# A change to a kernel

A Trainium2 kernel in raw Bass. Each change is traced through the code before it is run; then its result is given, and at the end why.

## The inputs

From the reference program:

~~~python
kernel_name = 'mk_cond_resid_d1_seqx_r2_324d77'
_drawn_inputs = setup_inputs
def setup_inputs(seed: int=0):
    np.random.seed(seed)
    _w = jnp.asarray
    def _rec_inputs():
        import jax
        import jax.numpy as jnp
        _rk = jax.random.key(seed)
        x = 7.22e-05 + 1 * jax.random.normal(jax.random.fold_in(_rk, 1), (16, 512, 1024), jnp.float32)
        _lenS = 512 - jax.random.randint(jax.random.fold_in(_rk, 7), (16,), 0, max(1, 512 // 4) + 1, jnp.int32)
        _lenS2 = 512 - jax.random.randint(jax.random.fold_in(_rk, 8), (16,), 0, max(1, 512 // 4) + 1, jnp.int32)
        cond_2048 = jax.random.bernoulli(jax.random.fold_in(_rk, 11), 0.5063, (16, 1024)).astype(jnp.float32)
        return (x, cond_2048)
    x, cond_2048 = _rec_inputs()
    def _L0_cond_setup():
        import jax, jax.numpy as jnp
        import numpy as np
        NH = 8
        NEG = -1e+30
        key = jax.random.key(seed)
        k1, k2, k3, k4 = jax.random.split(key, 4)
        B, D, T = (4, 512, 1024)
        x = jax.random.normal(k1, (B, D, T), dtype=jnp.float32)
        mask = jax.random.randint(k2, (B, T), 0, 2).astype(jnp.float32)
        lim = float(np.sqrt(6.0 / (D + D)))
        Wq = jax.random.uniform(k3, (D, D), dtype=jnp.float32, minval=-lim, maxval=lim)
        Wo = jax.random.uniform(k4, (D, D), dtype=jnp.float32, minval=-lim, maxval=lim)
        return {'x': x, 'mask': mask, 'Wq': Wq, 'Wo': Wo}
    _L0_cond_all = _L0_cond_setup()
    _L0_cond_in = {k: v for k, v in _L0_cond_all.items() if k in ('Wq', 'Wo')}
    del _L0_cond_all
    return {'x': x, 'cond_2048': cond_2048, 'L0_cond_Wq': _L0_cond_in['Wq'], 'L0_cond_Wo': _L0_cond_in['Wo']}
def setup_inputs(seed=0):
    import zlib
    import numpy as np
    out = dict(_drawn_inputs(seed))
    spreads = {}
    factors = {}
    for name, (base, spread) in spreads.items():
        noise = np.random.default_rng([zlib.crc32(name.encode()), seed]).standard_normal(out[name].shape)
        drawn = base * np.exp(spread * noise) if base else spread * noise
        out[name] = jnp.asarray(drawn.astype(out[name].dtype))
    for name, factor in factors.items():
        out[name] = (out[name] * factor).astype(out[name].dtype)
    return out
~~~

## The kernel

This version passes the check below. Parts that the changes do not touch are left out, as marked.

~~~python
from contextlib import ExitStack
import concourse.bass as bass
from concourse import mybir
P = 128
F32 = mybir.dt.float32
F32R = mybir.dt.float32r
BF16 = mybir.dt.bfloat16
F16 = mybir.dt.float16
I32 = mybir.dt.int32
ALU = mybir.AluOpType
ACT = mybir.ActivationFunctionType
AX = mybir.AxisListType
HEADS = 8
DK = 64
PAIRS = HEADS // 2
NEG = -1e30
# ... lines 17 to 44 stand in the diff
class Form:
    def __init__(self, name, NT, R, T, NP, NA, split):
        self.name, self.NT, self.R, self.T = name, NT, R, T
        self.C = NT * R
        self.H = self.C // 2
        self.NTALL = -(-T // R)
        self.RL = T - R * (self.NTALL - 1)
        self.NTAIL = self.NTALL - NT
        self.NB = 3 if split else 2
        self.NP, self.NA = NP, NA
        self.split = split
        self.values_at = {2: [(1, k) for k in range(NT)]} if split else \
            {k: [(0, k - 1) if k else (1, NT - 1)] for k in range(NT)}
    def rows(self, k):
        return self.RL if k == self.NTALL - 1 else self.R
def misc_jobs(form, has_prev, has_next):
    NT = form.NT
    table = {(h, k): [] for h in range(HEADS) for k in range(NT)}
    def whole(part, name, arg, at):
        table[at].append((part, name, arg, None))
    def in_chunks(name, arg, first, last):
        if first == last:
            table[first] += [(0, name, arg, (0, 1)), (1, name, arg, (2, 3))]
        else:
# ... lines 69 to 78 stand in the diff
        if has_next:
            for k, (h, at, part) in enumerate(XT_STEPS):
                whole(part, "xT", k, (h, at))
            whole(XBAR_STEP[2], "xbar", 0, XBAR_STEP[:2])
        for h in range(HEADS):
            if h > 0 or has_prev:
                whole(1, "L", h - 1, (h, 2))
            if h < HEADS - 1 or has_next:
                whole(1, "mT", h + 1, (h, MT_AT))
        for jobs in table.values():
# ... lines 89 to 97 left out
        for k, at in enumerate(FULL_OUT_AT):
            in_chunks("out", k, at, at)
    for at, pair in zip(FULL_PROJ_AT, FULL_PROJ):
        if at < (4, 0) or has_next:
            in_chunks("proj", pair, at, at)
    if has_next:
        for k in range(NT):
            whole(1, "xT", k, (3, k))
        whole(0, "xbar", 0, (7, 1))
        in_chunks("w", 0, (7, 3), (7, 3))
    for h in range(HEADS - 1 + has_next):
        whole(1, "mT", h + 1, (h, MT_AT))
# ... lines 110 to 116 stand in the diff
    if form.split:
        for i in range(NTAIL):
# ... lines 119 to 134 stand in the diff
    if has_prev:
        for i, at in enumerate(scatters):
# ... lines 137 to 145 stand in the diff
def vector_jobs(form, has_prev, has_next):
    table = {(h, k, a): [] for h in range(HEADS) for k in range(form.NT) for a in range(2)}
    for h in range(HEADS):
        if h > 0 or has_prev:
            for quarter, at in enumerate(RECIPROCAL_AT if form.split else [(2, 1), (3, 0), (3, 1), (4, 0)]):
                table[(h, *at)].append(("reciprocal", quarter))
            for half, at in enumerate(SCALE_AT if form.split else [(4, 1), (4, 1)]):
                table[(h, *at)].append(("scale", half))
    if form.split:
# ... lines 155 to 166 stand in the diff
            + [("V", (0, 0), 0), ("V", (0, 1), 0), ("proj", (1, 0), 0), ("proj", (1, 1), 0)]
            + [("proj", (2, 0), 0), ("mT", 0, 0), ("xbar", 0, -1), ("w", 0, -1)])
def tail_jobs(form):
    return [("L", -1, 0)] + [("out", k, 0) for k in range(form.NT)]
def with_banks(form):
    def bankless(name):
        return form.split and name == "mT"
    def give(job, back, at, two_back):
        name, arg = job
# ... lines 176 to 180 left out
        for name, arg, back in jobs:
# ... lines 182 to 186 left out
        for step, jobs in table.items():
# ... lines 188 to 198 left out
    front, at, end = give_list(front_jobs(form), 0, [None, None])
    first, at, end = give_table(tables[0], at, end)
    start = at
    mid, at, same_end = give_table(tables[1], at, one_later(end))
    assert same_end == end and (at - start) % 2 == 0
    last, at, end = give_table(tables[2], at, one_later(end))
    tail, _, _ = give_list(tail_jobs(form), at, one_later(end))
    return front, first, mid, last, tail
def at_least(eng, sem, value):
    if not isinstance(value, int) or value > 0:
        eng.wait_ge(sem, value)
def wait_alone(eng, sem, value, passed):
    if not isinstance(value, int) or value > 0:
        eng.wait_ge(sem, value)
        eng.sem_inc(passed, 1)
def attention_kernel(nc, x_rows, mask_t, wq, wqT, woT, out_rows, B, T, D):
    KD = D // P
    TT = T // P
    forms = [Form("small", 5, 108, T, 8, 2, True), Form("middle", 5, 116, T, 7, 2, True),
             Form("full", 8, 128, T, 2, 1, False)]
    SCALE = float(DK) ** -0.5
    with ExitStack() as ctx:
        def sb(name, shape, dt, stack=ctx):
            return stack.enter_context(nc.sbuf_tensor(name, shape, dt))
        def psum(name, shape, dt):
            return ctx.enter_context(nc.psum_tensor(name, shape, dt))
        def sem(name):
            return ctx.enter_context(nc.semaphore(name))
        ST = [psum(f"scores{i}", [P, 512], F32) for i in range(3)]
        MX = [psum(f"max_scores{i}", [P, 512], F32) for i in range(2)]
# ... lines 229 to 235 stand in the diff
        meanT = sb("meanT", [P, P], F32)
        n_all = sb("n_all", [P, B], F32)
        n_max = sb("n_max", [P, 1], F32)
        n_max_i = sb("n_max_i", [P, 1], I32)
        pos = sb("pos", [P, TT, B], F32)
        tokid = sb("tokid", [P, TT, B], F32)
        sems = {n: sem(n) for n in (
            "loaded mask_loaded consts_made iotas_made consts_cast mask_cast counted pos_step pos_done g_made g_kept "
            "place_step onehots_made perm_made idx_made jidx_made ops_cleared").split()}
        loaded, mask_loaded, consts_made, iotas_made, consts_cast, mask_cast, counted, pos_step, pos_done, g_made, \
            g_kept, place_step, onehots_made, perm_made, idx_made, jidx_made, ops_cleared = sems.values()
        s_ready, mx_ready, pv_done = sem("s_ready"), sem("mx_ready"), sem("pv_done")
        xT_ready, xbar_ready, w_ready = sem("xT_ready"), sem("xbar_ready"), sem("w_ready")
        proj_ready, v_ready, mT_ready = sem("proj_ready"), sem("v_ready"), sem("mT_ready")
        l_ready, out_ready = sem("l_ready"), sem("out_ready")
        exp_done, xT_kept, hi_done, v_kept = sem("exp_done"), sem("xT_kept"), sem("hi_done"), sem("v_kept")
# ... lines 252 to 258 stand in the diff
        pacc_step, tail_added = sem("pacc_step"), sem("tail_added")
        sp_passed, pool_passed = sem("sp_passed"), sem("pool_passed")
        dup = [sem(f"dup{i}") for i in range(SLOTS)]
        mrow_put = [sem(f"mrow_put{i}") for i in range(2)]
# ... lines 263 to 268 stand in the diff
        ones_b = sb("ones_b", [P, P], BF16, start)
        cnt = sb("cnt", [P, TT, B], F32, start)
        behind = sb("behind", [P, TT, B], F32, start)
        tokid_i = sb("tokid_i", [P, TT, B], I32, start)
        start.close()
        tensors = [{} for _ in forms]
        for f, t in zip(forms, tensors):
            own = ExitStack()
            def keep(name, shape, dt, stack=own, t=t, f=f):
                t[name] = sb(f"{f.name}_{name}", shape, dt, stack)
            keep("xg", [P, f.NB, f.NT, D], F32)
            if f.NTAIL:
                keep("xtail", [P, f.NTAIL, D], F32)
# ... lines 282 to 290 stand in the diff
            t["tileno"] = sb(f"{f.name}_tileno", [P, f.NTALL], F32, tables)
            t["tileno_i"] = sb(f"{f.name}_tileno_i", [P, f.NTALL], I32, tables)
            t["rowno"] = sb(f"{f.name}_rowno", [P, f.R], F32, tables)
            t["rowno_i"] = sb(f"{f.name}_rowno_i", [P, f.R], I32, tables)
            t["jidx_i"] = sb(f"{f.name}_jidx_i", [P, f.NTALL], I32, tables)
            t["boff_i"] = sb(f"{f.name}_boff_i", [P, B, f.NTALL], I32, tables)
            t["boff"] = sb(f"{f.name}_boff", [P, B, f.NTALL], F32, tables)
            t["hot_tile_f"] = sb(f"{f.name}_hot_tile_f", [P, TT, B, f.NTALL], F32, tables)
            t["hot_tile"] = sb(f"{f.name}_hot_tile", [P, TT, B, f.NTALL], F16, tables)
            t["hot_row"] = sb(f"{f.name}_hot_row", [P, TT, B, f.R], F16, tables)
# ... lines 301 to 333 left out
        def tokens(f, t, b, k):
            return t["xg"][:f.R, b % f.NB, k, :] if k < f.NT else t["xtail"][:f.rows(k), k - f.NT, :]
# ... lines 336 to 355 left out
        def _(sp):
# ... lines 357 to 359 left out
            def body(f, t, plan):
                NT, R = f.NT, f.R
                def copy_operands(s, h):
                    slot, r0, stage = h % SLOTS, DK * (h % 2), (h // 2) % 2
# ... lines 364 to 367 left out
                    for op, half, src in ((OPA, 0, hi), (OPA, 1, lo), (OPB, 0, hi), (OPB, 1, hi), (OPY, 0, hi),
                                          (OPX, 0, lo)):
                        sp.dma_start(t["ops"][DK * half:DK * half + DK, slot, op, :].bitcast(F32),
                                     src.bitcast(F32)).then_inc(dup[slot], 16)
# ... lines 372 to 390 left out
        def _(pool):
            nc.gpsimd.memset(ident[:], 0.0).then_inc(consts_made, 1)
# ... lines 393 to 403 left out
            def body(f, t, plan):
                NT, R, NTALL, NTAIL = f.NT, f.R, f.NTALL, f.NTAIL
                nc.gpsimd.iota(t["tileno_i"][:], pattern=[[1, NTALL]], base=0, channel_multiplier=0).then_inc(iotas_made, 1)
                nc.gpsimd.iota(t["rowno_i"][:], pattern=[[1, R]], base=0, channel_multiplier=0).then_inc(iotas_made, 1)
                nc.gpsimd.iota(t["jidx_i"][:], pattern=[[R, NTALL]], base=0, channel_multiplier=1).then_inc(iotas_made, 1)
                nc.gpsimd.iota(t["boff_i"][:], pattern=[[T, B], [0, NTALL]], base=0, channel_multiplier=0).then_inc(iotas_made, 1)
                def gather(b, k):
                    at_least(pool, scattered[k], 16 * (b + 1 - (f.NB if k < NT else 1)))
                    r = f.rows(k)
                    nc.gpsimd.indirect_dma_start(
                        out=tokens(f, t, b, k), out_offset=None, in_=x_rows,
                        in_offset=bass.IndirectOffsetOnAxis(ap=t["idx"][:r, b, k:k + 1], axis=0),
                    ).then_inc(gathered[k], 16)
                def scatter(b, k):
                    if k < NT:
                        wait_alone(pool, out_done, NT * b + k + 1, pool_passed)
                    else:
                        wait_alone(pool, tail_added, NTAIL * b + k - NT + 1, pool_passed)
                    r = f.rows(k)
                    nc.gpsimd.indirect_dma_start(
                        out=out_rows, in_=tokens(f, t, b, k), in_offset=None,
                        out_offset=bass.IndirectOffsetOnAxis(ap=t["idx"][:r, b, k:k + 1], axis=0),
                    ).then_inc(scattered[k], 16)
                def add_w(b, par, i):
                    if i == 0:
                        at_least(pool, w_kept, b + 1)
# ... lines 430 to 449 stand in the diff
                    else:
                        pool.wait_ge(xsum_step, (NTALL - 1) * b + k - 1)
                        other = acc[:r]
                    nc.gpsimd.tensor_tensor(acc[:r], other, tokens(f, t, b, k), ALU.add).then_inc(xsum_step, 1)
                def add_tile(s, h, k):
# ... lines 455 to 461 left out
                    pool.wait_ge(exp_done, 2 * (NT * s + k) + 2)
                    nc.gpsimd.tensor_tensor(acc, other, t["Pt"][:R, p0], ALU.add).then_inc(pacc_step, 1)
                pool.wait_ge(idx_made, 1)
                for k in range(NTALL):
                    gather(0, k)
                if f.split:
                    for i, (w, name) in enumerate(((wqT_sb, "wqT"), (woT_sb, "woT"))):
# ... lines 469 to 472 left out
                if f.split:
                    pool.wait_ge(wlo_done, 2)
                nc.gpsimd.memset(t["ops"][DK:P, :, OPX, :].bitcast(F32), 0.0).then_inc(ops_cleared, 1)
# ... lines 476 to 489 stand in the diff
                    for i in range(NTALL):
                        pool.wait_ge(scattered[i], 16 * B)
                run_batches(pool, f, plan, batch, tail)
            fitting_form(pool, body)
        @block.scalar
        def _(act):
            act.wait_ge(consts_made, 8)
            def body(f, t, plan):
                NT, R, C, H = f.NT, f.R, f.C, f.H
# ... lines 499 to 502 left out
                for k in range(KD):
                    act.wait_ge(g_made, k + 1)
                    nc.scalar.copy(G[:, k, :], MB[k % 2][:, 0:D]).then_inc(g_kept, 1)
                def job(name, arg, bank, b, par):
                    if name == "xT":
                        act.wait_ge(xT_ready, NT * (b + 1) + arg + 1)
                        at_least(act, proj_ready, 2 * PAIRS * (b + 1))
                        nc.scalar.copy(t["xcT"][:, :, R * arg:R * arg + R],
                                       MB[bank][:, 0:KD * R].rearrange("p (c r) -> p c r", c=KD)).then_inc(xT_kept, 1)
                        if arg + f.NA < NT:
                            zero_masked(b + 1, arg + f.NA)
                    elif name == "xbar":
                        act.wait_ge(xbar_ready, b + 2)
                        at_least(act, w_ready, b + 1)
                        nc.scalar.copy(t["xbarT"][:].rearrange("p k n -> p (k n)"), MB[bank][:, 0:KD * P]).then_inc(xbar_kept, 1)
                    elif name == "w":
                        act.wait_ge(w_ready, b + 2)
                        at_least(act, out_done, NT * b)
                        at_least(act, tail_added, f.NTAIL * b)
                        nc.scalar.copy(t["w"][:, 1 - par, :], MB[bank][:, 0:D]).then_inc(w_kept, 1)
                    elif name == "proj":
                        g, half = arg
                        p = PAIRS * b + g
                        act.wait_ge(proj_ready, 2 * p + half + 1)
                        at_least(act, lo_done, 2 * p - 2)
                        at_least(act, dup[(2 * g) % SLOTS], 96 * (2 * b + g // 2))
                        at_least(act, dup[(2 * g + 1) % SLOTS], 96 * (2 * b + g // 2))
                        at_least(act, v_ready, 2 * p - 2)
                        cols = slice(half * H, half * H + H)
                        nc.scalar.copy(t["H"][:, g % 2, cols], MB[bank][:, 0:H]).then_inc(hi_done, 1)
                    elif name == "V":
                        g, part = arg
                        p = PAIRS * b + g
                        n = min(4, NT - 4 * part)
                        act.wait_ge(v_ready, 2 * p + part + 1)
                        at_least(act, pv_done, NT * (2 * p - 2))
                        nc.scalar.copy(t["V"][:R, g % 2, 4 * part:4 * part + n, :],
                                       MB[bank][:R, 0:n * P].rearrange("r (k c) -> r k c", k=n)).then_inc(v_kept, 1)
                def keep_sums(s, bank):
                    act.wait_ge(l_ready, s + 1)
                    at_least(act, ctx_done, s)
                    nc.scalar.activation(t["rsum"][:], MB[bank][:, 0:H], ACT.Identity,
                                         bias=tiny[:, 0:1]).then_inc(rsum_done, 1)
                def max_row(h, b, s, bank):
                    act.wait_ge(mT_ready, s + 1)
                    at_least(act, mrow_put[h % 2], 16 * ((HEADS // 2) * b + h // 2))
                    row = CT[:NT, H:H + R] if f.split else MB[bank][:NT, 0:R]
                    nc.scalar.copy(t["mrow"][:, h % 2, :], row).then_inc(mrow_done, 1)
                def keep_ctx(s, h):
                    act.wait_ge(pv_done, NT * (s + 1))
                    at_least(act, ctx_done, s)
                    nc.scalar.copy(t["ctxraw"][:], CT[:, 0:H]).then_inc(ct_kept, 1)
                def ctx_high(b, pair):
                    act.wait_ge(ctx_done, HEADS * b + 2 * pair + 2)
                    at_least(act, out_ready, NT * b)
# ... lines 558 to 568 stand in the diff
                    if name == "mT":
                        max_row(0, 0, 0, bank)
                    else:
                        job(name, arg, bank, 0 if name in ("proj", "V") else -1, 1)
                def batch(b, par, table, has_prev, has_next):
                    for h in range(HEADS):
                        s = HEADS * b + h
                        for k in range(NT):
# ... lines 577 to 584 stand in the diff
                                ko, so = ko + NT, so - 1
                            at_least(act, pacc_step, (NT - 1) * so + max(ko, 1))
                            for half in range(2):
# ... lines 588 to 594 stand in the diff
                                    continue
                                if name == "L":
                                    keep_sums(s - 1, bank)
                                elif name == "mT":
                                    max_row(arg, b, s + 1, bank)
                                else:
                                    job(name, arg, bank, b, par)
                            if f.split and (h, k) in CTX_HIGH_AT:
                                pair = CTX_HIGH_AT[h, k]
# ... lines 604 to 618 left out
        def _(dve):
# ... lines 620 to 624 left out
            nc.vector.tensor_copy(identR[:], ident[:]).then_inc(consts_cast, 1)
            dve.wait_ge(counted, 1)
            nc.vector.tensor_copy(cnt[:].rearrange("p t b -> p (t b)"), ST[0][:, 0:TT * B]).then_inc(pos_step, 1)
            nc.vector.tensor_copy(n_all[:], ST[1][:, 0:B]).then_inc(pos_step, 1)
            dve.wait_ge(pos_step, 3)
            nc.vector.tensor_tensor(behind[:], tokid[:], cnt[:], ALU.subtract).then_inc(pos_step, 1)
            nc.vector.tensor_reduce(n_max[:], n_all[:], AX.X, ALU.max).then_inc(pos_step, 1)
            dve.wait_ge(pos_step, 5)
            nc.vector.tensor_tensor(behind[:], behind[:], n_all[:].unsqueeze(1).to_broadcast([P, TT, B]),
                                    ALU.add).then_inc(pos_step, 1)
# ... lines 635 to 639 left out
            nc.vector.tensor_tensor(cnt[:], cnt[:], mask_f[:], ALU.mult).then_inc(pos_step, 1)
            dve.wait_ge(pos_step, 8)
            nc.vector.tensor_tensor(pos[:], cnt[:], behind[:], ALU.add).then_inc(pos_done, 1)
            def body(f, t, plan):
                NT, R, C, H, NTALL = f.NT, f.R, f.C, f.H, f.NTALL
# ... lines 645 to 648 left out
                nc.vector.tensor_copy(t["jidx"][:], t["jidx_i"][:]).then_inc(jidx_made, 1)
                nc.vector.tensor_copy(t["boff"][:], t["boff_i"][:]).then_inc(place_step, 1)
                nc.vector.tensor_scalar(t["jh"][:], pos[:], float(R), None, ALU.is_ge).then_inc(place_step, 1)
                chain = 4
                for i in range(2, NTALL):
                    dve.wait_ge(place_step, chain)
                    nc.vector.scalar_tensor_tensor(out=t["jh"][:], in0=pos[:], scalar=float(R * i), in1=t["jh"][:],
                                                   op0=ALU.is_ge, op1=ALU.add).then_inc(place_step, 1)
                    chain += 1
                dve.wait_ge(place_step, chain)
                nc.vector.scalar_tensor_tensor(out=t["jl"][:], in0=t["jh"][:], scalar=-float(R), in1=pos[:],
                                               op0=ALU.mult, op1=ALU.add).then_inc(place_step, 1)
# ... lines 661 to 667 left out
                nc.vector.tensor_tensor(t["hot_tile"][:].rearrange("p t b i -> p (t b) i"), hot_f, flat(tokid),
                                        ALU.mult).then_inc(onehots_made, 1)
                nc.vector.tensor_tensor(t["hot_row"][:, :, 0], t["rowno"][:].unsqueeze(1).to_broadcast([P, TT, R]),
                                        t["jl"][:, :, 0].unsqueeze(2).to_broadcast([P, TT, R]),
                                        ALU.is_equal).then_inc(onehots_made, 1)
                for tt in range(TT):
                    nc.vector.tensor_tensor(t["hot_row"][:, tt, 1:], t["rowno"][:].unsqueeze(1).to_broadcast([P, B - 1, R]),
                                            t["jl"][:, tt, 1:].unsqueeze(2).to_broadcast([P, B - 1, R]),
                                            ALU.is_equal).then_inc(onehots_made, 1)
                    if tt == 0:
# ... lines 678 to 693 stand in the diff
                    if k == 1:
                        at_least(dve, xbar_ready, b)
                        dve.wait_ge(gathered[0], 16 * (b + 1))
                        other = tokens(f, t, b, 0)
                    else:
                        dve.wait_ge(xsum_step, (NTALL - 1) * b + k - 1)
                        other = acc[:r]
                    nc.vector.tensor_tensor(acc[:r], other, tokens(f, t, b, k), ALU.add).then_inc(xsum_step, 1)
                def reduce_max(s, h, m):
                    dve.wait_ge(mx_ready, 2 * NT * s + m + 1)
                    nc.vector.tensor_reduce(t["mxp"][:R, h % 2, m // 2, m % 2:m % 2 + 1], MX[m % 2][:R, 0:H], AX.X,
                                            ALU.max).then_inc(mx_red, 1)
                    if m == 2 * NT - 1:
                        dve.wait_ge(mx_red, 2 * NT * (s + 1))
                        at_least(dve, mT_ready, s - 1)
                        nc.vector.tensor_reduce(t["mcol"][:R, h % 2, :], t["mxp"][:R, h % 2], AX.X, ALU.max,
                                                negate=True).then_inc(mcol_done, 1)
                def job(name, arg, bank, b, par, s):
                    if name == "proj":
                        g, half = arg
                        p = PAIRS * b + g
                        dve.wait_ge(hi_done, 2 * p + half + 1)
                        cols = slice(half * H, half * H + H)
                        nc.vector.tensor_tensor(t["L"][:, g % 2, cols], MB[bank][:, 0:H],
                                                t["H"][:, g % 2, cols].bitcast(F32), ALU.subtract).then_inc(lo_done, 1)
                    elif name == "out":
                        finish_tile(b - 1, 1 - par, arg, bank)
                    elif name == "xT" and f.split:
                        dve.wait_ge(xT_kept, NT * (b + 1) + arg + 1)
                        cols = slice(R * arg, R * arg + R)
                        nc.vector.tensor_tensor(t["xcT_lo"][:, :, cols],
                                                MB[bank][:, 0:KD * R].rearrange("p (c r) -> p c r", c=KD),
                                                t["xcT"][:, :, cols].bitcast(F32), ALU.subtract).then_inc(xlo_done, 1)
# ... lines 727 to 730 left out
                def ctx_low(b, pair):
                    dve.wait_ge(ctx_hi_done, PAIRS * b + pair + 1)
                    nc.vector.tensor_tensor(t["ctxT_lo"][:, pair, :], t["ctx"][:, pair % 2, :],
                                            t["ctxT"][:, pair, :].bitcast(F32), ALU.subtract).then_inc(ctx_lo_done, 1)
                def scale(s, h, b, par, half):
# ... lines 736 to 749 left out
                    if half == 1:
                        last.then_inc(ctx_done, 1)
                def alone(name, arg, b, par, h):
                    if name == "reciprocal":
                        reciprocal(HEADS * b + h, arg)
                    elif name == "scale":
                        if h < 0:
                            scale(HEADS * b + h, HEADS + h, b - 1, 1 - par, arg)
                        else:
# ... lines 759 to 780 stand in the diff
                                        t["boff"][:R, 1:], ALU.add).then_inc(idx_made, 1)
                quarter = -(-(NTALL - 1) // 4)
                for name, arg, bank, before in plan[0]:
# ... lines 784 to 786 left out
                    job(name, arg, bank, -1 if name == "xT" else 0, 1 if name == "xT" else 0, 0)
# ... lines 788 to 825 left out
        def _(pe):
# ... lines 827 to 835 left out
            def body(f, t, plan):
                NT, R, C, H, NTALL = f.NT, f.R, f.C, f.H, f.NTALL
                def order(b, bank, col):
                    for tt in range(TT):
# ... lines 840 to 845 stand in the diff
                for k in range(KD):
                    at_least(pe, g_kept, k - 1)
                    for m in range(KD):
                        last = nc.tensor.matmul(MB[k % 2][:, 0:D], wq_sb[:, m, P * k:P * k + P], woT_sb[:, m, :],
# ... lines 850 to 885 left out
                def times_values(s, p, h, k):
# ... lines 887 to 891 left out
                    for half in range(2):
                        pe.wait_ge(exp_done, 2 * (NT * s + k) + half + 1)
# ... lines 894 to 915 left out
                def product(out, left, left_whole, left_at, right, right_whole, right_at, c):
# ... lines 917 to 921 left out
                    for i, (a, z) in enumerate(((0, 0), (0, 1), (1, 0))):
# ... lines 923 to 925 left out
                def job(name, arg, bank, before, b, par, s, chunks=range(KD)):
                    mb = None if bank is None else MB[bank]
                    if before and chunks[0] == 0:
                        bank_left(before[0], before[1], b + before[2])
                    if name == "xT":
# ... lines 931 to 937 stand in the diff
                        for c in range(KD):
                            last = nc.tensor.matmul(mb[:, P * c:P * c + P], t["xsum"][:R, P * c:P * c + P], meanT[:R, :],
                                                    start=True, stop=True)
                        last.then_inc(xbar_ready, 1)
                    elif name == "w":
                        if chunks[0] == 0:
                            pe.wait_ge(xbar_kept, b + 2)
                        for c in chunks:
                            last = nc.tensor.matmul(mb[:, 0:D], t["xbarT"][:, c, :], G[:, c, :],
# ... lines 947 to 958 left out
                    elif name == "V":
                        g, part = arg
                        pe.wait_ge(lo_done, 2 * (PAIRS * b + g) + 2)
                        for i in range(min(4, NT - 4 * part)):
                            cols = tile_cols(4 * part + i)
                            nc.tensor.matmul(mb[:R, P * i:P * i + P], t["H"][:, g % 2, cols], identR[:],
                                             start=True, stop=False)
                            last = nc.tensor.matmul(mb[:R, P * i:P * i + P], t["L"][:, g % 2, cols], identR[:],
                                                    start=False, stop=True)
                        last.then_inc(v_ready, 1)
                    elif name == "mT":
                        pe.wait_ge(mcol_done, s + 1)
                        if f.split:
# ... lines 972 to 978 stand in the diff
                            last = nc.tensor.matmul(mb[DK * half:DK * half + DK, 0:H], ones64[:R, :],
                                                    t["Pacc"][:R, arg % HEADS % f.NA, half, :], start=True, stop=True)
                        last.then_inc(l_ready, 1)
                    elif name == "out":
                        if chunks[0] == 0:
                            pe.wait_ge(ctx_lo_done if f.split else ctx_done, (PAIRS if f.split else HEADS) * b)
                        for c in chunks:
                            last = product(mb[:R, 0:D], "ctxT", t["ctxT"],
# ... lines 987 to 1006 left out
                def batch(b, par, table, has_prev, has_next):
                    for h in range(HEADS):
                        s = HEADS * b + h
                        for k in range(NT):
                            ahead = h < HEADS - 2 or has_next
# ... lines 1012 to 1035 left out
def kernel(x, cond_2048, L0_cond_Wq, L0_cond_Wo):
# ... lines 1037 to 1040 left out
    B, D, T = x.shape
# ... lines 1042 to 1056 left out
~~~

## The check

Each version is built for the chip and then run in the instruction-level simulator with its race detector on. The run must end, and the outputs must be finite and agree with the reference within bounds. A version can fail by a data race, a semaphore race, a deadlock, NaN or inf, wrong values, a read of memory that it has not written, or a refusal by the build. The simulator fills memory that was never written with NaN and refuses most reads of bytes that still belong to an earlier tile.

## Change 1, to the kernel above

~~~diff
--- before.py
+++ after.py
@@ -17,28 +17,28 @@
 SLOTS = 4
 OPA, OPB, OPY, OPX = range(4)
 PAIR_STEPS = [
-    ((0, 0), (0, 1), "proj", (2, 1)), ((0, 4), (0, 4), "proj", (3, 0)), ((1, 0), (1, 1), "proj", (3, 1)),
+    ((0, 0), (0, 1), "proj", (2, 1)), ((0, 3), (0, 4), "proj", (3, 0)), ((1, 0), (1, 1), "proj", (3, 1)),
     ((1, 3), (1, 4), "out", 0), ((2, 0), (2, 1), "out", 1), ((2, 3), (2, 4), "out", 2), ((3, 0), (3, 1), "out", 3),
     ((3, 3), (3, 4), "out", 4),
-    ((4, 4), (4, 4), "proj", (4, 0)), ((5, 0), (5, 1), "proj", (4, 1)), ((5, 4), (5, 4), "proj", (5, 0)),
+    ((4, 3), (4, 3), "proj", (4, 0)), ((4, 4), (4, 4), "proj", (4, 1)), ((5, 3), (5, 4), "proj", (5, 0)),
     ((6, 0), (6, 1), "proj", (5, 1)), ((7, 0), (7, 1), "proj", (6, 0)), ((7, 3), (7, 4), "w", 0)]
-V_STEPS = {1: (0, 3), 2: (4, 3), 3: (5, 3), 4: (6, 3)}
-XT_STEPS = [(4, 0, 0), (4, 0, 1), (4, 1, 0), (4, 1, 1), (4, 2, 0)]
-XBAR_STEP = (7, 1, 1)
+V_STEPS = {1: ((0, 2, 1), (0, 3, 0)), 2: ((4, 0, 0), (4, 0, 1)), 3: ((5, 0, 0), (5, 1, 0)), 4: ((6, 3, 0), (6, 4, 0))}
+XT_STEPS = [(1, 2, 1), (2, 2, 1), (3, 2, 1), (4, 1, 0), (4, 2, 1)]
+XBAR_STEP = (6, 2, 1)
 MT_AT = 1
 CTX_HIGH_AT = {(0, 4): 3, (4, 1): 0, (4, 4): 1, (6, 4): 2}
 CTX_LOW_AT = {(1, 1, 0): 3, (4, 4, 0): 0, (5, 1, 0): 1, (7, 1, 0): 2}
 RECIPROCAL_AT = [(2, 1), (2, 1), (2, 1), (2, 1)]
 SCALE_AT = [(3, 0), (3, 1)]
-MASKS_AT = (2, 4, 1)
-MASKED_AT = [(3, 3), (3, 4)]
-ADD_W_AT = [(0, 0), (0, 1), (1, 0), (1, 1), (2, 0)]
-GATHER_AT = [(0, 3), (0, 4), (1, 3), (2, 1), (2, 4)]
-SCATTER_AT = [(2, 2), (3, 0), (3, 3), (4, 0), (4, 3)]
-SCATTER_TAIL_AT = [(1, 4), (2, 3), (3, 1), (3, 4), (4, 1)]
-GATHER_TAIL_AT = [(4, 2), (4, 4), (5, 0), (5, 1), (5, 3)]
-VECTOR_SUM_AT = {1: (5, 0, 1), 2: (5, 1, 0), 3: (5, 1, 1), 4: (5, 4, 1), 5: (6, 0, 1), 6: (6, 1, 0)}
-POOL_SUM_AT = {7: (6, 1), 8: (6, 3), 9: (6, 4)}
+MASKED_AT = [(0, 0), (0, 1)]
+ADD_W_AT = [(0, 0), (0, 1), (0, 3), (0, 4), (1, 0)]
+SCATTER_TAIL_AT = [(1, 1), (1, 3), (1, 4), (2, 0), (2, 1)]
+GATHER_TAIL_AT = [(2, 3), (2, 4), (3, 0), (3, 1), (3, 3)]
+SCATTER_AT = [(3, 4), (4, 0), (4, 1), (5, 0), (5, 1)]
+TAIL_SUM_AT = [(4, 3), (4, 4), (5, 2), (5, 3), (5, 4)]
+GATHER_AT = [(6, 0), (6, 1), (6, 3), (6, 4), (7, 0)]
+SUM_AT = [(7, 1), (7, 2), (7, 3), (7, 4)]
+FIRST_SUM_AT = [(2, 1), (2, 2), (3, 1), (3, 2)]
 FULL_PROJ_AT = [(0, 3), (1, 3), (2, 3), (4, 2), (4, 3), (5, 3), (6, 3), (7, 3)]
 FULL_PROJ = [(2, 1), (3, 0), (3, 1), (4, 0), (4, 1), (5, 0), (5, 1), (6, 0)]
 FULL_OUT_AT = [(0, 5), (0, 5), (0, 6), (0, 6), (0, 7), (0, 7), (1, 1), (1, 3)]
@@ -69,10 +69,10 @@
             table[first] += [(0, name, arg, (0,)), (1, name, arg, (1,))]
             table[last] += [(0, name, arg, (2,)), (1, name, arg, (3,))]
     if form.split:
-        for pair, (h, k) in V_STEPS.items():
+        for pair, places in V_STEPS.items():
             if pair < PAIRS or has_next:
-                whole(0, "V", (pair, 0), (h, k))
-                whole(1, "V", (pair, 1), (h, k))
+                for i, (h, k, part) in enumerate(places):
+                    whole(part, "V", (pair, i), (h, k))
         for first, last, name, arg in PAIR_STEPS:
             if (has_prev if name == "out" else has_next if name == "w" or arg[0] >= PAIRS else True):
                 in_chunks(name, arg, first, last)
@@ -110,7 +110,7 @@
     for jobs in table.values():
         jobs.sort(key=lambda entry: entry[0])
     return table
-def pool_jobs(form, has_prev, has_next):
+def pool_jobs(form, has_prev, has_next, has_third):
     NT, NTAIL = form.NT, form.NTAIL
     table = {(h, k): [] for h in range(HEADS) for k in range(NT)}
     steps = list(table)
@@ -119,16 +119,18 @@
             table[ADD_W_AT[i]].append(("add_w", i))
             table[SCATTER_TAIL_AT[i]].append(("scatter", NT + i))
             if has_next:
-                table[GATHER_TAIL_AT[i]].append(("gather", NT + i))
+                table[GATHER_TAIL_AT[i]].append(("gather", 1, NT + i))
+                table[TAIL_SUM_AT[i]].append(("sum_tokens", 1, NT + i))
         for i in range(NT):
             if has_prev:
                 table[SCATTER_AT[i]].append(("scatter", i))
-            if has_next:
-                table[GATHER_AT[i]].append(("gather", i))
-        if has_next:
-            for i, at in POOL_SUM_AT.items():
-                if i < form.NTALL:
-                    table[at].append(("sum_tokens", i))
+            if has_third:
+                table[GATHER_AT[i]].append(("gather", 2, i))
+        for i in range(1, NT):
+            if has_third:
+                table[SUM_AT[i - 1]].append(("sum_tokens", 2, i))
+            if not has_prev:
+                table[FIRST_SUM_AT[i - 1]].append(("sum_tokens", 1, i))
         return table
     scatters = [steps[steps.index(at) + 2] for at in FULL_OUT_AT]
     gathers = [max(steps[steps.index(at) + 2], (1, 4)) for at in scatters]
@@ -137,9 +139,9 @@
             table[at].append(("scatter", i))
     if has_next:
         for i in range(NT):
-            table[gathers[i]].append(("gather", i))
+            table[gathers[i]].append(("gather", 1, i))
         for i in range(1, NT):
-            table[4 + (i - 1) // 3, (i - 1) % 3].append(("sum_tokens", i))
+            table[4 + (i - 1) // 3, (i - 1) % 3].append(("sum_tokens", 1, i))
     return table
 def masked_at(form):
     return MASKED_AT if form.split else [(2, 4)]
@@ -155,12 +157,6 @@
         for at, pair in CTX_LOW_AT.items():
             if pair < PAIRS - 1 or has_prev:
                 table[at].append(("ctx_low", pair))
-    if has_next:
-        table[MASKS_AT if form.split else (2, 3, 1)].append(("masks", 0))
-        if form.split:
-            for i, at in VECTOR_SUM_AT.items():
-                if i < form.NTALL:
-                    table[at].append(("sum_tokens", i))
     return table
 def front_jobs(form):
     return ([("xT", k, -1) for k in range(form.NT)] + [("proj", (0, 0), 0), ("proj", (0, 1), 0)]
@@ -229,7 +225,6 @@
         CT = psum("ctx_psum", [P, 512], F32)
         MB = [psum(f"misc{i}", [P, 512], F32) for i in range(2)]
         G = sb("G", [P, KD, D], F32)
-        ident = sb("ident", [P, P], F32)
         identR = sb("identR", [P, P], F32R)
         ones64 = sb("ones64", [P, DK], F32)
         tiny = sb("tiny", [P, 1], F32)
@@ -252,7 +247,7 @@
         xbar_kept, w_kept, ct_kept = sem("xbar_kept"), sem("w_kept"), sem("ct_kept")
         whi_done, ctx_hi_done = sem("whi_done"), sem("ctx_hi_done")
         mx_red, mcol_done, mrow_done, lo_done = sem("mx_red"), sem("mcol_done"), sem("mrow_done"), sem("lo_done")
-        ctx_done, xv_done, xsum_step, mask_step = sem("ctx_done"), sem("xv_done"), sem("xsum_step"), sem("mask_step")
+        ctx_done, xv_done, xsum_step, masks_made = sem("ctx_done"), sem("xv_done"), sem("xsum_step"), sem("masks_made")
         out_step, out_done, rsum_done = sem("out_step"), sem("out_done"), sem("rsum_done")
         recip_step, xlo_done, ctx_lo_done = sem("recip_step"), sem("xlo_done"), sem("ctx_lo_done")
         wlo_done = sem("wlo_done")
@@ -263,6 +258,7 @@
         gathered = [sem(f"gathered{i}") for i in range(max(f.NTALL for f in forms))]
         scattered = [sem(f"scattered{i}") for i in range(max(f.NTALL for f in forms))]
         start = ExitStack()
+        ident = sb("ident", [P, P], F32, start)
         mask_f = sb("mask_f", [P, TT, B], F32, start)
         mask_b = sb("mask_b", [P, TT, B], BF16, start)
         tri = sb("tri", [P, P], BF16, start)
@@ -282,9 +278,9 @@
             keep("xcT", [P, KD, f.C], F32R if f.split else F32)
             keep("idx", [P, B, f.NTALL], I32)
             keep("jidx", [P, f.NTALL], F32)
-            keep("valid", [P, f.NB, f.NT], F32)
-            keep("inv", [P, f.NB, f.NT], F32)
-            keep("kbias", [P, f.NB, f.NT], F32)
+            keep("valid", [P, B, f.NT], F32)
+            keep("inv", [P, B, f.NT], F32)
+            keep("kbias", [P, B, f.NT], F32)
             tables = ExitStack()
             t["jh"] = sb(f"{f.name}_jh", [P, TT, B], F32, tables)
             t["jl"] = sb(f"{f.name}_jl", [P, TT, B], F32, tables)
@@ -430,20 +426,19 @@
                         at_least(pool, xsum_step, (NTALL - 1) * (b + 1))
                     r, xk = f.rows(NT + i), tokens(f, t, b, NT + i)
                     nc.gpsimd.tensor_tensor(xk, xk, t["w"][:r, par, :], ALU.add).then_inc(tail_added, 1)
-                def job(name, arg, b, par):
+                def job(name, ahead, arg, b, par):
                     if name == "scatter":
                         scatter(b - 1 if arg < NT else b, arg)
                     elif name == "gather":
-                        gather(b + 1, arg)
+                        gather(b + ahead, arg)
                     elif name == "add_w":
                         add_w(b, par, arg)
                     elif name == "sum_tokens":
-                        sum_tokens(b + 1, arg)
+                        sum_tokens(b + ahead, arg)
                 def sum_tokens(b, k):
                     acc, r = t["xsum"], f.rows(k)
                     pool.wait_ge(gathered[k], 16 * (b + 1))
                     if k == 1:
-                        at_least(pool, out_done, NT * (b - 1))
                         at_least(pool, xbar_ready, b)
                         pool.wait_ge(gathered[0], 16 * (b + 1))
                         other = tokens(f, t, b, 0)
@@ -476,14 +471,17 @@
                 nc.gpsimd.memset(t["ops"][DK:P, :, OPY, :].bitcast(F32), 0.0).then_inc(ops_cleared, 1)
                 pool.wait_ge(ops_cleared, 2)
                 nc.gpsimd.memset(t["ops"][DK:DK + 1, :, OPY, :].bitcast(F32), 1.0).then_inc(ops_cleared, 1)
+                if f.split:
+                    for k in range(NT):
+                        gather(1, k)
                 def batch(b, par, table, has_prev, has_next):
-                    jobs = pool_jobs(f, has_prev, has_next)
+                    jobs = pool_jobs(f, has_prev, has_next, b + 2 < B)
                     for h in range(HEADS):
                         for k in range(NT):
                             if k > 0:
                                 add_tile(HEADS * b + h, h, k)
-                            for name, arg in jobs[h, k]:
-                                job(name, arg, b, par)
+                            for name, *ahead, arg in jobs[h, k]:
+                                job(name, ahead[0] if ahead else 0, arg, b, par)
                 def tail(jobs):
                     for i in range(NT):
                         scatter(B - 1, i)
@@ -558,11 +556,11 @@
                     nc.scalar.copy(t["ctxT"][:, pair, :], t["ctx"][:, pair % 2, :]).then_inc(ctx_hi_done, 1)
                 def zero_masked(b, k):
                     act.wait_ge(gathered[k], 16 * (b + 1))
-                    if k == 0:
-                        act.wait_ge(mask_step, 3 * (b + 1))
+                    if b == 0 and k == 0:
+                        act.wait_ge(masks_made, 3)
                     at_least(act, xT_ready, NT * b + k + 1 - f.NA)
                     nc.scalar.mul(t["xv"][:R, (NT * b + k) % f.NA, :], tokens(f, t, b, k),
-                                  t["valid"][:R, b % f.NB, k:k + 1]).then_inc(xv_done, 1)
+                                  t["valid"][:R, b, k:k + 1]).then_inc(xv_done, 1)
                 for k in range(f.NA):
                     zero_masked(0, k)
                 for name, arg, bank, before in plan[0]:
@@ -577,8 +575,6 @@
                             if k == 1 and not f.split and (h > 0 or has_prev):
                                 keep_ctx(s - 1, h - 1)
                             n = NT * s + k
-                            if h == 0 and k == 0:
-                                act.wait_ge(mask_step, 3 * (b + 1))
                             at_least(act, pv_done, n - f.NP + 1)
                             ko, so = k - f.NP, s
                             while ko < 0:
@@ -588,7 +584,7 @@
                                 act.wait_ge(s_ready, 2 * n + half + 1)
                                 nc.scalar.activation(t["Pt"][:R, (NT * s + k) % f.NP, half, :],
                                                      ST[(2 * (NT * h + k) + half) % 3][:R, 0:H], ACT.Exp,
-                                                     bias=t["kbias"][:R, b % f.NB, k:k + 1],
+                                                     bias=t["kbias"][:R, b, k:k + 1],
                                                      scale=SCALE).then_inc(exp_done, 1)
                             for part, name, arg, chunks, bank, before, ends in table[h, k]:
                                 if not ends:
@@ -678,16 +674,6 @@
                         dve.wait_ge(perm_made, 1)
                         nc.vector.tensor_tensor(t["idx"][:R, 0], ST[0][:R, 0:NTALL], t["boff"][:R, 0],
                                                 ALU.add).then_inc(idx_made, 1)
-                def masks(b):
-                    n = n_all[:, bass.ds(b, 1)]
-                    j = t["jidx"][:, 0:NT]
-                    slot = b % f.NB
-                    at_least(dve, exp_done, 2 * NT * HEADS * (b + 1 - f.NB))
-                    at_least(dve, out_done, NT * (b + 1 - f.NB))
-                    nc.vector.tensor_scalar(t["valid"][:, slot, :], j, n, None, ALU.is_lt).then_inc(mask_step, 1)
-                    nc.vector.tensor_scalar(t["inv"][:, slot, :], j, n, None, ALU.is_ge).then_inc(mask_step, 1)
-                    nc.vector.tensor_scalar(t["kbias"][:, slot, :], j, n, NEG, ALU.is_ge, ALU.mult).then_inc(mask_step, 1)
-                    dve.wait_ge(mask_step, 3 * (b + 1))
                 def sum_tokens(b, k):
                     acc, r = t["xsum"], f.rows(k)
                     dve.wait_ge(gathered[k], 16 * (b + 1))
@@ -759,22 +745,24 @@
                             scale(HEADS * b + h, h, b, par, arg)
                     elif name == "ctx_low":
                         ctx_low(b - 1 if arg == PAIRS - 1 else b, arg)
-                    elif name == "sum_tokens":
-                        sum_tokens(b + 1, arg)
-                    elif name == "masks":
-                        masks(b + 1)
                 def finish_tile(b, par, k, bank):
-                    xk, slot = tokens(f, t, b, k), b % f.NB
+                    xk = tokens(f, t, b, k)
                     dve.wait_ge(out_ready, NT * b + k + 1)
                     dve.wait_ge(w_kept, b + 1)
-                    at_least(dve, out_done, NT * b + k)
-                    nc.vector.scalar_tensor_tensor(out=t["xsum"][:R], in0=MB[bank][:R, 0:D],
-                                                   scalar=t["valid"][:R, slot, k:k + 1], in1=xk, op0=ALU.mult,
+                    nc.vector.scalar_tensor_tensor(out=xk, in0=MB[bank][:R, 0:D],
+                                                   scalar=t["valid"][:R, b, k:k + 1], in1=xk, op0=ALU.mult,
                                                    op1=ALU.add).then_inc(out_step, 1)
                     dve.wait_ge(out_step, NT * b + k + 1)
-                    nc.vector.scalar_tensor_tensor(out=xk, in0=t["w"][:R, par, :], scalar=t["inv"][:R, slot, k:k + 1],
-                                                   in1=t["xsum"][:R], op0=ALU.mult, op1=ALU.add).then_inc(out_done, 1)
-                masks(0)
+                    nc.vector.scalar_tensor_tensor(out=xk, in0=t["w"][:R, par, :], scalar=t["inv"][:R, b, k:k + 1],
+                                                   in1=xk, op0=ALU.mult, op1=ALU.add).then_inc(out_done, 1)
+                hot = [P, B, NT]
+                j = t["jidx"][:, 0:NT].unsqueeze(1).to_broadcast(hot)
+                n = n_all[:].unsqueeze(2).to_broadcast(hot)
+                dve.wait_ge(jidx_made, 1)
+                nc.vector.tensor_tensor(t["valid"][:], j, n, ALU.is_lt).then_inc(masks_made, 1)
+                nc.vector.tensor_tensor(t["inv"][:], j, n, ALU.is_ge).then_inc(masks_made, 1)
+                dve.wait_ge(masks_made, 2)
+                nc.vector.tensor_scalar(t["kbias"][:], t["inv"][:], NEG, None, ALU.mult).then_inc(masks_made, 1)
                 dve.wait_ge(perm_made, B)
                 nc.vector.tensor_tensor(t["idx"][:R, 1:],
                                         ST[2][:R, NTALL:B * NTALL].rearrange("p (b i) -> p b i", b=B - 1),
@@ -840,6 +828,7 @@
                         last = nc.tensor.matmul(bank[:R, col], t["hot_row"][:, tt, b, :], t["hot_tile"][:, tt, b, :],
                                                 start=(tt == 0), stop=(tt == TT - 1))
                     last.then_inc(perm_made, 1)
+                pe.wait_ge(consts_cast, 1)
                 pe.wait_ge(onehots_made, 2)
                 order(0, ST[0], slice(0, NTALL))
                 pe.wait_ge(loaded, 48)
@@ -931,7 +920,7 @@
                         pe.wait_ge(xv_done, NT * (b + 1) + arg + 1)
                         for c in range(KD):
                             last = nc.tensor.transpose(mb[:, R * c:R * c + R], t["xv"][:R, (NT * (b + 1) + arg) % f.NA, P * c:P * c + P],
-                                                       ident[:R, :R])
+                                                       identR[:R, :R].bitcast(F32))
                         last.then_inc(xT_ready, 1)
                     elif name == "xbar":
                         pe.wait_ge(xsum_step, (NTALL - 1) * (b + 2))
@@ -972,7 +961,7 @@
                             at_least(pe, ctx_done, s - 2)
                             at_least(pe, mrow_done, s)
                         row = CT[:NT, H:H + R] if f.split else mb[:NT, 0:R]
-                        nc.tensor.transpose(row, t["mcol"][:R, arg % 2, :], ident[:R, :R]).then_inc(mT_ready, 1)
+                        nc.tensor.transpose(row, t["mcol"][:R, arg % 2, :], identR[:R, :R].bitcast(F32)).then_inc(mT_ready, 1)
                     elif name == "L":
                         pe.wait_ge(pacc_step, (NT - 1) * (s + 1))
                         for half in range(2):
~~~

### Trace

1. Hunks in order.
 - Schedule constants: `proj (3,0)`, `(4,0)`, `(4,1)`, `(5,0)` move; new V, xT, xbar, gather, scatter and sum places. `V_STEPS` carries parts. `pool_jobs` gains `has_third`.
 - `vector_jobs` loses masks and sums. `ident` moves to the `start` stack.
 - `mask_step` becomes `masks_made`. `valid`, `inv`, `kbias` grow to `[P, B, NT]`.
 - Pool: `job` takes `ahead`, the `out_done` wait leaves `sum_tokens`, and `gather(1,k)` comes before the batches.
 - ACT: one wait on `masks_made`, index `b`. DVE: masks made once, `finish_tile` in place.
 - PE: `consts_cast` wait, and transposes through `identR`.

2. Sizes. small: R=108, NT=5, NTALL=10, NTAIL=5. middle: R=116, NTALL=9, NTAIL=4. full: 8, 8, 0. B=16.

3. PAIR_STEPS. H slot `g % 2` is guarded by `at_least(act, v_ready, 2 * p - 2)`.
 - b=0, proj (4,0), p=4: needs 6. V0 and V1 give 4, and V2 at (4,0) gives 6, before (4,3).
 - proj (5,0), p=5: needs 8; V3 at (5,0),(5,1) gives it before (5,3).
 - proj (6,0) at (7,0): needs 10; V4 at (6,3),(6,4) gives it.
 - proj (3,0), p=3: needs 4. V1 part 1 sits at (0,3) part 0, and the proj chunk shares that part. V is appended first and the sort on part is stable, so V is issued first.

4. V slots: `at_least(act, pv_done, NT * (2 * p - 2))`. For V1 of batch b≥1, p=4b+1 needs all 8b heads. The last of them, head 7, runs at step k=2 of (0,2), where V(1,0) also stands. Does PE block on ACT before issuing those values? Within (0,2) PE issues V into one bank and L into the other. Reuse of V's bank comes with V(1,1) at (0,3), after the values. No cycle. V2 at (4,0) needs 2 heads; V3 at (5,0) needs 4, with head 3's values at (4,2); V4 at (6,3) needs 6, with head 5's at (6,2).

5. xT: ACT overwrites `xcT` after `proj_ready >= 8(b+1)`. Front gives 5 and (0,1), (0,4), (1,1) give three more, so xT at (1,2) is met. xT 4 at (4,2) precedes proj (4,0) at (4,3). `xv` has two slots: tiles 0 and 1 are masked at (0,0),(0,1), tile k+2 after xT k, with `xT_ready` protecting the old slot.

6. Token sums, small form. `xsum_step` must count in order.
 - Batch 0: DVE front makes 9.
 - During batch 0, Pool adds batch 1's k=1..4 at (2,1)..(3,2), then k=5..9 at (4,3)..(5,4), reaching 18.
 - PE xbar at (6,2) waits 18 and raises `xbar_ready` to 2. Pool at (7,1) starts batch 2 with `xbar_ready >= 2`, so `xsum` is not overwritten early.
 - During batch 1 only the tail sums of batch 2 come before its xbar, giving 27.
 - Batch 13 sums the head of 15, batch 14 its tail, and no later sums exist. Middle works with 8 per batch.

7. Why the `out_done` wait could go: `finish_tile` used `xsum` as scratch. Now it writes `xk`, waits `out_step`, then reads `xk` for the second operation. The same-engine read after write has its semaphore. Scatter waits `out_done`, raised by the second write.

8. Ring of three. `gather(b+2,k)` waits `16*b` on `scattered[k]`, which covers the scatter of b-1 in the same slot. Those scatters are at (3,4)..(5,1), gathers from (6,0). b=0: slot 2 is fresh. Tail: scatter (1,1).., gather (2,3).. waits `16*(b+1)`. `add_w` at (0,0) waits the sums and `w_kept`. Closed.

9. Does `gather(1,k)` read `idx[:,1]` before its write? Pool's visible wait is `idx_made, 1`, while columns 1 onward raise it to 2. Lines 469 to 472 are left out, and a second `if f.split:` follows them. The printed `gather` and `batch` hold no wait for 2, although the old batch code gathered batch 1 too. The deciding line is unseen.

10. Shared semaphore: `gather(0,k)` and `gather(1,k)` both raise `gathered[k]`. The Trainium skill's DMA page warns that two DMAs in flight on one semaphore can satisfy a wait early. Pool stands behind `wlo_done >= 2`. Where is that raised? The weights follow gather 0 on Pool, and the printed stretch up to the front loop does not raise it. Likely it comes late enough for the first gather's count to be complete. The exact place is unseen. Later trips: Pool itself waits `gathered[k] >= 16(b+2)` at SUM_AT before `gather(b+2,k)`; for b=0, FIRST_SUM_AT does. Tile 0 is waited with k=1.

11. Masks. DVE waits `jidx_made`; `n_all` was ordered by `pos_step`. Broadcast shapes `[P,16,NT]` match and both inputs start at partition 0. `kbias` is `inv` times -1e30 after `masks_made` 2, giving -1e30 or -0.0. ACT waits 3 in its first `zero_masked(0,0)`, before any exp, and nothing rewrites the tables.

12. `b == 0` and `b + 2 < B`: is `b` a Python int? `at_least` tolerates non-int values, and `par` is passed separately. If the middle batches ran in a runtime loop, these Python tests on `b` would be in doubt. `run_batches` is left out. `(NT * s + k) % f.NP` with NP=7 would need a changing register remainder per batch, which favours unrolling. This stays a risk.

13. `ident` bytes now lie under the start of `xg` (30,720 bytes in small), first written by `gather(0,0)`. Chain: identR copy raises `consts_cast`, PE waits it, then `perm_made`, `idx_made`, gather. Closed. Transposes read `identR` as F32, where 0 and 1 are exact, after the same wait. No printed use of `ident` follows.

14. Space: small adds 780 bytes for the masks and returns 512 of ident; full adds 1,344 against 512. The total cannot be formed from the printed lines.

15. Weighing: no printed line fails. Riskiest is `gather(1,k)`, closed on the semaphore side by `pool.wait_ge(wlo_done, 2)` as far as visible. Next come the `idx_made` wait and the type of `b`, both unseen. The schedule counts agree on every traced trip. The forecast is a pass, with a semaphore race as the chief alternative.

Verdict before the run: it passes the check (chance of passing: 69 in 100).

### Result

The version failed with a semaphore race.

~~~text
SemaphoreRace: Pool (I-5118) increments semaphore 162:gathered0 from 16 to 32 and is not ordered after Activation (I-16092)'s wait for it >= 16, which can be met by Pool (I-5078) (incremented it to 16) and also by this update: on hardware the wait may pass after either.
~~~

## Trying a fix

Pool's I-5118 raises gathered0 from 16 to 32, while Activation's I-16092 waits for 16, the count that Pool's I-5078 supplies. Activation's wait is the one in `zero_masked(0, 0)`; the two increments are those of `gather(0, 0)` and the new early `gather(1, 0)`. In `gather(1, k)` the slot wait is 16 * (1 + 1 - 3), so none is emitted, and `wlo_done` orders the second DMA after neither Activation's wait nor the first DMA's completion. Step 10 saw the sharing but trusted `wlo_done`. The added loop set this off, for every k below NT. A repair must put each second increment behind the first one: Pool waits for `gathered[k]` at 16 just before `gather(1, k)`. That covers Activation and DVE alike. Later gathers already follow Pool's waits in `sum_tokens` or, for the first tails, its `add_w` wait.

~~~diff
--- before.py
+++ after.py
@@ -474,4 +474,5 @@
                 if f.split:
                     for k in range(NT):
+                        pool.wait_ge(gathered[k], 16)
                         gather(1, k)
                 def batch(b, par, table, has_prev, has_next):
~~~

Each increment to 32 now follows the counted increment to 16, so every wait for 16 is safe on all five semaphores. The wait depends only on `gather(0, k)`, issued earlier by Pool, so it closes no cycle and takes no memory. What remains is a second fault behind the first: the order of `idx` columns 1 onward, the new bank schedule and the type of `b` rest partly on unseen lines. A pass is likelier than not. Chance of passing: 77 in 100.

The patched version passed the check.

The pass confirms that Pool's wait in the new loop removes the reported race; it does not test the wait's need at each k alone, and the patched version was not run on a chip. The race detector reports no race on `idx` either, though the lines that would order the reads of its later columns are not printed. The patch cures the fault, giving up overlap between the two gathers of one tile. "Later gathers already follow" is false for the full form: its first gathers of batch 1 follow `add_tile`'s `exp_done` waits. "A repair must put each second increment behind the first one" is too strict: an order after every wait for 16 would also do.

## Why change 1 failed

For a wait for at least a count, an increment that the wait did not count is safe when it is ordered after the wait, or after the increments that the wait counted. The early `gather(1, k)` had neither order.

Before the change, batch 1 was gathered from (0, 3). By then `add_tile` had waited on `exp_done`, and ACT issues its exps after its batch 0 waits.

The Trainium skill's page "DMA: Bandwidth & Descriptors" adds that two DMAs in flight on one semaphore can fill a count before the first has landed. How likely that was here on a chip hangs on how long after the first gather Pool reaches the second, and some of the lines between them are not printed.

The trace in hindsight. Step 10 reached the right semaphore and the right page warning, and its question, whether the first gather's count is complete before the second gather, would have settled the case. It then let `wlo_done`, whose place it called unseen, stand for an order. The race report shows that this wait gives none behind the first gather's increment. Nor was ACT's `act.wait_ge(gathered[k], 16 * (b + 1))` set against the new increment. In print, the first chain from ACT back to Pool is `w_kept`, on which `add_w` waits at (0, 0), after the new loop.

Step 15 called the semaphore side closed by `pool.wait_ge(wlo_done, 2)`, which repeats the error. The `idx_made` question of step 9 and the loop question of step 12 are not faults that the check reports: the patched version leaves both places alone and passes. The recounted sizes, `v_ready` values and `xsum_step` values hold.

To carry over. When a gather is moved ahead so that two batches signal one semaphore, list every engine that waits for the earlier count. Then find a printed wait that puts the later increment after each of those waits, or after the increments that they count. A wait whose source is unseen does not by itself show such an order.
